# A change to a kernel

A Trainium2 kernel in raw Bass. Each change is traced through the code before it is run; then its result is given, and at the end why.

## The inputs

From the reference program:

~~~python
kernel_name = 'mk_macaron_d1_jaxref_r8_7475c8'
~~~

The reference program's inputs, by name, type and shape:

~~~text
L0_attn_x: float32 [2, 512, 256]
L0_attn_Wq: float32 [256, 128]
L0_attn_Wk: float32 [256, 128]
L0_attn_Wkg1: float32 [256, 16]
L0_attn_Wkg2: float32 [16, 128]
L0_attn_bkg2: float32 [128]
L0_attn_Wv: float32 [256, 256]
L0_attn_Wg: float32 [256, 256]
L0_attn_bg: float32 [256]
L0_attn_Wo: float32 [256, 256]
L0_attn_ln1_w: float32 [256]
L0_attn_ln2_w: float32 [256]
L0_attn_W1: float32 [256, 704]
L0_attn_W3: float32 [256, 704]
L0_attn_W2: float32 [704, 256]
L0_ffn_weight: float32 [256, 256]
L0_ffn_bias: float32 [256]
~~~

## The kernel

This version passes the check below. Parts that the changes do not touch are left out, as marked.

~~~python
from contextlib import ExitStack
import numpy as np
import concourse.bass as bass
from concourse import mybir
F32 = mybir.dt.float32
F32R = mybir.dt.float32r
BF16 = mybir.dt.bfloat16
I32 = mybir.dt.int32
ALU = mybir.AluOpType
ACT = mybir.ActivationFunctionType
AX = mybir.AxisListType
P = 128
B, L, D = 2, 512, 256
KC = D // P
NT = L // P
H = 16
KD = D // 2 // H
HD = D // H
RANK = 16
HID = 704
NH = 6
LAST = HID - (NH - 1) * P
OCT = P // H
QMAX, QMIN = 127.0, -128.0
ROUND = 12582912.0
EPS = 1e-5
NORMALIZER = 16.0
KSCALE = float(D // H) ** -0.5
STAGES = 3
VB = 10
VG = 2
AHEAD = 6
PIECES = [("v0", 256), ("v1", 256), ("k", 256), ("q", 256), ("g0", 256), ("g1", 256)]
FULL = HID - LAST
PIECES2 = [("o", 512), ("w1a", FULL), ("w3a", FULL), ("w1b", FULL), ("w3b", FULL), ("wl", 4 * LAST),
           ("w2a", 768), ("w2b", 768)]
def schedule():
    def norm(b):
        yield ("quant", 1, b, 0)
        if b == 0:
            yield ("wquant",)
        yield ("quant", 1, b, 1)
        for j in range(2):
            yield ("ffn", 1, b, j)
            yield ("norm1", b, j)
        for j in range(2):
            yield ("xnT", 1, b, j)
    def prologue(b):
        yield from norm(b)
        yield ("v", b, 0)
        yield ("v", b, 1)
        yield ("z", b)
        yield ("k", b)
        yield ("decay", b)
        yield ("q", b)
        yield ("g", b, 0)
        yield ("g", b, 1)
    def attention_out(b):
        yield ("mean", b)
        yield ("silug", b)
        yield ("var", b)
        yield ("gate", b)
        for j in range(2):
            yield ("wo", b, j)
            yield ("norm2", b, j)
        for j in range(2):
            yield ("xnT", 2, b, j)
    def mlp(b):
        for n in range(NH):
            yield ("up", b, n)
        yield ("down", b, 0)
        yield ("quant", 2, b, 0)
        yield ("down", b, 1)
        yield ("ffn", 2, b, 0)
        yield ("quant", 2, b, 1)
        yield ("ffn", 2, b, 1)
    def scans(b, side, most):
        for d in range(AHEAD):
            yield ("kv", b, d)
        for d in range(HD):
            if d + AHEAD < HD:
                yield ("kv", b, d + AHEAD)
            yield ("scan", b, d)
            if d == OCT:
                yield ("ocopy", b, 0)
            for _ in range(most[d]):
                n = next(side, None)
                if n:
                    yield n
        yield ("ocopy", b, 1)
    s = [("split", p) for p, _ in PIECES]
    s += [("consts",), ("gatew",)]
    s += list(prologue(0))
    pieces2 = iter([("split", p) for p, _ in PIECES2])
    for i, n in enumerate(scans(0, prologue(1), [1] * HD)):
        s.append(n)
        if n[0] == "scan" and n[2] % 2:
            n = next(pieces2, None)
            if n:
                s.append(n)
    s += [n for n in prologue(1) if n not in s]
    s += list(pieces2)
    late = list(mlp(0))
    side = iter(list(attention_out(0)) + late[:MLP_EARLY])
    s += list(scans(1, side, [1] * HD))
    s += list(side)
    late, other = iter(late[MLP_EARLY:]), attention_out(1)
    for n in other:
        s.append(n)
        m = next(late, None)
        if m:
            s.append(m)
    s += list(late)
    s += list(mlp(1))
    return s
MLP_EARLY = 4
SCHEDULE = schedule()
def nth(*stage):
    same = [s for s in SCHEDULE if s[0] == stage[0]]
    return same.index(stage) + 1
def bank_plan():
    uses, turn = [], 0
    def take(key, numbers):
        nonlocal turn
        uses.append((key, numbers[turn % len(numbers)]))
        turn += 1
    for s in SCHEDULE:
        kind = s[0]
        after = kind in ("mean", "var", "wo", "up", "down") or kind in ("quant", "ffn", "xnT") and s[1] == 2
        b = s[2] if kind in ("quant", "ffn", "xnT") else s[1] if len(s) > 1 else 0
        free = [0, 1, 6, 7] if after and b == 0 else [0, 1, 2, 3, 6, 7] if after else [6, 7] if b else [6, 7, 4, 5]
        if kind == "wquant":
            take(("wqT",), free)
            take(("ws",), free)
        elif kind == "gatew":
            take(("lowT",), free)
            take(("low",), free)
        elif kind in ("quant", "ffn", "xnT", "v", "k", "mean", "var", "wo", "down", "z"):
# ... lines 139 to 143 left out
        elif kind == "q":
            uses.append((s, (0, 2)[b]))
        elif kind == "up":
            if s[2] < NH - 1:
                take(("upa", *s[1:]), free)
                take(("upb", *s[1:]), free)
            else:
                take(("upab", b), free)
        elif kind == "scan" and s[2] % OCT == 0:
            uses.append((("o", b, s[2] // OCT), 4 + s[2] // OCT))
    plan, fills, last = {}, [0] * 8, [None] * 8
    for key, number in uses:
        fills[number] += 1
        plan[key] = (number, fills[number], last[number])
        last[number] = key
    return plan
PLAN = bank_plan()
def macaron_block(nc, x, Wq, Wk, Wkg1, Wkg2, bkg2, Wv, Wg, bg, Wo, ln1_w, ln2_w, W1, W3, W2,
                  ffn_weight, ffn_bias, out):
    ctx = ExitStack()
    with ctx:
        def sb(name, shape, dt=F32):
            return ctx.enter_context(nc.sbuf_tensor(name, shape, dt))
        def sem(name):
            return ctx.enter_context(nc.semaphore(name))
# ... lines 169 to 182 left out
        kv = sb("kv", [P, VB, L])
# ... lines 184 to 193 left out
        stage = sb("stage", [P, STAGES, 768])
        W = {}
# ... lines 196 to 198 left out
        ident_bf = sb("ident_bf", [P, P], BF16)
        ones = sb("ones", [P, P])
        headmean = sb("headmean", [P, P])
        pick = sb("pick", [P, 2, 32])
# ... lines 203 to 207 left out
        half_bias = sb("half_bias", [P, D])
        kg1 = sb("kg1", [P, KC, RANK])
        kg1T = sb("kg1T", [RANK, KC, P])
        kg2 = sb("kg2", [RANK, P])
        bz = sb("bz", [P, 1])
        bgc = sb("bgc", [P, 2])
        lnw = sb("lnw", [P, 2, KC])
# ... lines 215 to 219 left out
        var = sb("var", [P, B, NT])
# ... lines 221 to 228 left out
        bank = [ctx.enter_context(nc.psum_tensor(f"bank{i}", [P, L], F32)) for i in range(8)]
        v_dram = nc.dram_tensor("v_dram", (B, D, L), F32).ap()
        filled = [sem(f"filled{i}") for i in range(8)]
        x_loaded = [sem(f"x_loaded{i}") for i in range(B)]
        centered = sem("centered")
        staged = [sem(f"staged{i}") for i in range(STAGES)]
        stage_hi = sem("stage_hi")
        stage_lo = sem("stage_lo")
        w_loaded = sem("w_loaded")
        small_loaded = sem("small_loaded")
        kg_loaded = sem("kg_loaded")
        const_step = sem("const_step")
        wq_ready = sem("wq_ready")
        wqT_ready = sem("wqT_ready")
        diag_ready = sem("diag_ready")
        ws_ready = sem("ws_ready")
        kg1T_ready = sem("kg1T_ready")
# ... lines 246 to 250 left out
        matrices_ready = sem("matrices_ready")
        moments_ready = sem("moments_ready")
# ... lines 253 to 262 left out
        xq_ready = sem("xq_ready")
        xqT_ready = sem("xqT_ready")
        xn_ready = sem("xn_ready")
        xT_hi_ready = sem("xT_hi_ready")
        xT_lo_ready = sem("xT_lo_ready")
        v_ready = sem("v_ready")
        v_stored = sem("v_stored")
        v_spread = [sem(f"v_spread{i}") for i in range(VB // VG)]
        k_ready = sem("k_ready")
        abs_ready = sem("abs_ready")
        min_ready = sem("min_ready")
        ln_ready = sem("ln_ready")
        ffn_read = sem("ffn_read")
        lnvar_ready = sem("lnvar_ready")
# ... lines 277 to 280 left out
        qs_ready = sem("qs_ready")
        summed = sem("summed")
        o_ready = sem("o_ready")
# ... lines 284 to 343 left out
        def to_fill(eng, key):
            number, _, former = PLAN[key]
            if former:
                eng.wait_ge(*read_by(former))
            return bank[number], filled[number]
        def complete(eng, key):
            number, fills, _ = PLAN[key]
            eng.wait_ge(filled[number], fills)
            return bank[number]
# ... lines 353 to 380 left out
        ALLP = PIECES + PIECES2
        COLS = dict(ALLP)
        PIECE_NO = {name: i for i, (name, _) in enumerate(ALLP)}
        def piece_views(name, split, source):
            if name in ("g0", "g1"):
                return (split.rearrange("p (d h) -> p d h", h=H), source.rearrange("p (h d) -> p d h", d=HD))
            return split, source
        def piece_dma(eng, name):
            i = PIECE_NO[name]
            slot = i % STAGES
            if i >= STAGES:
                eng.wait_ge(stage_hi, i - STAGES + 1)
                eng.wait_ge(stage_lo, i - STAGES + 1)
            for col, src, parts in piece_source(name):
                dst = stage[parts, slot, col:col + int(np.prod(src.shape[1:]))]
                if len(src.shape) == 3:
                    dst = dst.rearrange("p (k n) -> p k n", k=src.shape[1])
                eng.dma_start(dst, src).then_inc(staged[slot], 16)
        def staged_count(name):
            i = PIECE_NO[name]
            return 16 * sum(len(piece_source(ALLP[j][0])) for j in range(i % STAGES, i + 1, STAGES))
        block = ctx.enter_context(nc.Block())
        @block.sync
        def _(sync):
            for j in range(2):
                sync.dma_start(x_in[:, 2 * j:2 * j + 2, :],
                               x[0, j * D:j * D + D, :].rearrange("(i p) c -> p i c", p=P)).then_inc(x_loaded[j], 16)
            for p, _ in PIECES[:STAGES]:
                piece_dma(sync, p)
            for s in SCHEDULE:
                if s[0] == "split":
                    i = PIECE_NO[s[1]] + STAGES
                    if i < len(ALLP):
                        piece_dma(sync, ALLP[i][0])
                elif s[0] == "norm1" and s[1] == 0:
                    j = s[2]
                    sync.wait_ge(centered, j + 1)
                    sync.wait_ge(xb_ready, j + 1)
                    sync.dma_start(x_in[:, 2 * j:2 * j + 2, :],
                                   x[1, j * D:j * D + D, :].rearrange("(i p) c -> p i c", p=P)
                                   ).then_inc(x_loaded[j], 16)
                elif s[0] == "v":
                    _, b, t = s
                    sync.wait_ge(v_ready, nth(*s))
                    sync.dma_start(v_dram[b, t * P:t * P + P, :], v_sb[:, t, :]).then_inc(v_stored, 16)
                elif s[0] == "kv" and s[2] % VG == 0:
                    _, b, d = s
                    n = b * HD + d
                    sync.wait_ge(v_stored, 32 * (b + 1))
                    if n >= VB:
                        sync.wait_ge(summed, n - VB + VG)
                    src = v_dram[b].rearrange("(h d) t -> h d t", d=HD)
                    for c in range(VG):
                        sync.dma_start(kv[:, (n + c) % VB, :], src[:, d + c, :].unsqueeze(1).broadcast_to([H, KD, L])
                                       ).then_inc(v_spread[n // VG % (VB // VG)], 16)
                elif s[0] == "ffn" and s[1] == 2:
                    _, _, b, j = s
                    sync.wait_ge(y_ready, 2 * b + j + 1)
                    sync.dma_start(out[b, j * D:j * D + D, :].rearrange("(i p) c -> p i c", p=P), y_sb[:, j, :, :]
                                   ).then_inc(stored[j], 16)
            for j in range(2):
                sync.wait_ge(stored[j], 16 * B)
        @block.gpsimd
        def _(pool):
            pool.memset(ident[:, :], 0.0).then_inc(const_step, 1)
            pool.wait_ge(const_step, 1)
            pool.affine_select(out=ident[:, :], in_=ident[:, :], compare_op=ALU.not_equal, fill=1.0,
                               base=0, pattern=[[-1, P]], channel_multiplier=1).then_inc(const_step, 1)
            pool.memset(half_exp[:, :, :], -0.5).then_inc(const_step, 1)
            pool.memset(ones[:, :], 1.0).then_inc(const_step, 1)
            pool.memset(epsc[:, :], EPS).then_inc(const_step, 1)
            pool.memset(pick[:, :, :], 0.0).then_inc(const_step, 1)
            pool.wait_ge(const_step, 6)
            pool.tensor_copy(ident_bf[:, :], ident[:, :]).then_inc(const_step, 1)
            pool.wait_ge(small_loaded, 16 * 8)
            pool.tensor_scalar(half_bias[:, :], half_bias[:, :], 0.5, 0.0, ALU.mult, ALU.add).then_inc(const_step, 1)
            pool.wait_ge(const_step, 8)
            steps = 0
            def step():
                nonlocal steps
                steps += 1
                return steps
            for s in SCHEDULE:
# ... lines 464 to 473 left out
                elif s[0] == "quant":
                    _, st, b, j = s
                    tiles = slice(2 * j, 2 * j + 2)
                    bias = half_bias[:, :].unsqueeze(1).broadcast_to([P, 2, D])
                    if st == 1:
                        pool.wait_ge(x_loaded[j], 16 * (b + 1))
                        pool.tensor_tensor(x1[:, b, tiles, :], x_in[:, tiles, :], bias, ALU.add).then_inc(xb_ready, 1)
                    else:
                        pool.wait_ge(x2_ready, 2 * b + j + 1)
                        pool.tensor_tensor(xin[:, b, tiles, :], x1[:, b, tiles, :], bias, ALU.add
                                           ).then_inc(x2b_ready, 1)
                    pool.wait_ge(moments_ready, nth(*s))
                    pool.tensor_scalar(var[:, b, tiles], mv[:, b, tiles, 1], 1.0, EPS, ALU.mult, ALU.add
                                       ).then_inc(pool_step, 1)
                    pool.wait_ge(pool_step, step())
                    pool.tensor_tensor(var[:, b, tiles], var[:, b, tiles], half_exp[:, 0, :], ALU.pow
                                       ).then_inc(pool_step, 1)
                    pool.wait_ge(pool_step, step())
                    pool.tensor_tensor(xs[:, b, tiles], amax[:, b, tiles], var[:, b, tiles], ALU.mult
                                       ).then_inc(pool_step, 1)
                    pool.wait_ge(pool_step, step())
                    pool.tensor_scalar(xs[:, b, tiles], xs[:, b, tiles], 1.0 / QMAX, 1e-12, ALU.mult, ALU.max
                                       ).then_inc(xs_ready, 1)
                elif s[0] == "norm1":
                    _, b, j = s
                    tiles = slice(2 * j, 2 * j + 2)
                    pool.wait_ge(nvar_ready, 2 * b + j + 1)
                    pool.tensor_tensor(nrs[:, b, j, :, :], nvar[:, b, j, :, :], half_exp[:, :, :], ALU.pow
                                       ).then_inc(nrs_ready, 1)
                    pool.wait_ge(nrs_ready, 2 * b + j + 1)
                    pool.tensor_tensor(nmr[:, b, tiles], mv[:, b, tiles, 0], nrs[:, b, j, 0, :], ALU.mult
                                       ).then_inc(pool_step, 1)
                    pool.wait_ge(pool_step, step())
                    pool.tensor_scalar(nmr[:, b, tiles], nmr[:, b, tiles], -1.0, 0.0, ALU.mult, ALU.add
                                       ).then_inc(nmr_ready, 1)
                elif s[0] == "kv":
                    _, b, d = s
                    n = b * HD + d
                    group = n // VG
                    pool.wait_ge(k_ready, b + 1)
                    pool.wait_ge(v_spread[group % (VB // VG)], 16 * VG * (group // (VB // VG) + 1))
                    pool.tensor_tensor(kv[:, n % VB, :], kv[:, n % VB, :], k_sb[:, b, :], ALU.mult
                                       ).then_inc(kv_ready, 1)
                elif s[0] == "gate":
                    b = s[1]
                    pool.wait_ge(g_ready, 2 * b + 2)
                    pool.wait_ge(osq_ready, 2 * b + 2)
                    for t in range(2):
                        pool.tensor_tensor(oc[:, t, :], oc[:, t, :], gs[:, b, t, :], ALU.mult).then_inc(sg_ready, 1)
                elif s[0] == "norm2":
                    _, b, j = s
                    tiles = slice(2 * j, 2 * j + 2)
                    pool.wait_ge(ssum_ready, NT * b + 2 * j + 2)
                    pool.tensor_scalar(mrs[:, b, tiles], ssum[:, b, tiles], 1.0 / D, EPS, ALU.mult, ALU.add
                                       ).then_inc(pool_step, 1)
                    pool.wait_ge(pool_step, step())
# ... lines 530 to 542 left out
                                       ).then_inc(h_lo_ready, 1)
                    if n == NH - 1:
                        pool.wait_ge(h_lo_ready, i + 1)
        @block.scalar
        def _(act):
            act.dma_start(w_in[:, :, :], ffn_weight.rearrange("(j p) c -> p j c", p=P)).then_inc(w_loaded, 16)
            act.dma_start(half_bias[:, :], ffn_bias.unsqueeze(0).broadcast_to([P, D])).then_inc(small_loaded, 16)
            act.dma_start(kg1[:, :, :], Wkg1.rearrange("(k p) n -> p k n", p=P)).then_inc(kg_loaded, 16)
            act.dma_start(kg2[:, :], Wkg2).then_inc(kg_loaded, 16)
            act.dma_start(bz[:, :], bkg2.unsqueeze(1)).then_inc(small_loaded, 16)
            for i, w in enumerate((ln1_w, ln2_w)):
                for k in range(KC):
                    act.dma_start(lnw[:, i, k:k + 1], w[k * P:k * P + P].unsqueeze(1)).then_inc(small_loaded, 16)
            for t in range(2):
                src = bg.rearrange("(h d) -> d h", d=HD)[t * OCT:t * OCT + OCT, :]
                act.dma_start(bgc[:, t:t + 1], src.unsqueeze(2), allow_slow_non_contiguous=True).then_inc(small_loaded, 16)
            steps = 0
            act.preload_act_table_set("natural_log_exp_and_others")
            for s in SCHEDULE:
                if s[0] == "split":
                    name = s[1]
                    i, cols = PIECE_NO[name], COLS[name]
# ... lines 565 to 580 left out
                elif s[0] == "quant":
# ... lines 582 to 586 left out
                    act.activation(xqT[:, :, j * D:j * D + D], pb[:, 0:D].bitcast(BF16).rearrange(
                        "p (k n) -> p k n", k=KC), ACT.Copy).then_inc(xqT_ready, 1)
                elif s[0] == "norm1":
                    _, b, j = s
# ... lines 591 to 594 left out
                                       bias=nmr[:, b, i:i + 1]).then_inc(xin_ready, 1)
                elif s[0] == "xnT":
                    _, st, b, j = s
                    n = nth(*s)
                    pb = complete(act, s)
                    if n == 1:
                        act.wait_ge(small_loaded, 16 * 8)
                    if n > 2 and j == 0:
                        complete(act, [("g", 0, 1), ("g", 1, 1), ("upab", 0)][(n - 1) // 2 - 1])
                    for k in range(KC):
                        act.activation(xT_hi[:, k, j * D:j * D + D], pb[:, k * D:k * D + D], ACT.Identity,
                                       scale=lnw[:, st - 1, k:k + 1]).then_inc(xT_hi_ready, 1)
                elif s[0] == "v":
                    _, b, t = s
# ... lines 609 to 612 left out
                elif s[0] == "z":
                    b = s[1]
                    pb = complete(act, s)
                    if b:
                        act.wait_ge(gl_ready, 1)
                        act.preload_act_table_set("natural_log_exp_and_others")
                    act.activation(lg[:, :], pb[:, :], ACT.Abs, bias=bz[:, :]).then_inc(abs_ready, 1)
                    act.wait_ge(abs_ready, b + 1)
                    act.activation(lg[:, :], lg[:, :], ACT.Exp, scale=-1.0).then_inc(scalar_step, 1)
# ... lines 622 to 643 left out
                elif s[0] == "ocopy":
                    _, b, t = s
                    act.wait_ge(summed, b * HD + (t + 1) * OCT)
                    if b:
                        act.wait_ge(oT_lo_ready, 2 * b)
                    act.activation(oc[:, t, :], bank[4 + t][:, :], ACT.Copy).then_inc(o_ready, 1)
                elif s[0] == "mean":
                    b = s[1]
# ... lines 652 to 694 left out
        def _(pe):
            def product3(dst, lhs, rhs, first, last):
                pe.matmul(dst, lhs[0], rhs[0], start=first, stop=False)
                pe.matmul(dst, lhs[0], rhs[1], start=False, stop=False)
                return pe.matmul(dst, lhs[1], rhs[0], start=False, stop=last)
            def project(key, pieces):
                pb, full = to_fill(pe, key)
                for k in range(KC):
                    mm = product3(pb[:, :], pieces[k], (xT_hi[:, k, :], xT_lo[:, k, :]), k == 0, k == KC - 1)
                mm.then_inc(full, 1)
            def both(name, a, b):
                return (W[name][0][:, a:b], W[name][1][:, a:b])
            for s in SCHEDULE:
                if s[0] == "wquant":
                    pe.wait_ge(wq_ready, 1)
                    pb, full = to_fill(pe, ("wqT",))
                    t = pb[:, 0:D].bitcast(BF16).rearrange("p (k n) -> p k n", k=KC)
                    for k in range(KC):
                        for j in range(2):
                            mm = pe.transpose(t[:, k, j * P:j * P + P], wq_bf[:, j, k * P:k * P + P], ident_bf[:, :])
                    mm.then_inc(full, 1)
                    pe.wait_ge(diag_ready, 2)
                    pb, full = to_fill(pe, ("ws",))
                    pe.matmul(pb[:, 0:D], ones[:, :], wdiag[:, :, :].rearrange("p j n -> p (j n)"),
                              start=True, stop=True).then_inc(full, 1)
                elif s[0] == "gatew":
                    pe.wait_ge(const_step, 7)
                    pe.wait_ge(kg_loaded, 32)
                    pb, full = to_fill(pe, ("lowT",))
                    for k in range(KC):
                        mm = pe.transpose(pb[0:RANK, k * P:k * P + P], kg1[:, k, :], ident[:, :])
                    mm.then_inc(full, 1)
                    pe.wait_ge(kg1T_ready, 1)
                    pb, full = to_fill(pe, ("low",))
                    for k in range(KC):
                        mm = pe.matmul(pb[:, k * P:k * P + P], kg1T[:, k, :], kg2[:, :], start=True, stop=True)
                    mm.then_inc(full, 1)
                elif s[0] == "quant":
                    _, st, b, j = s
                    pe.wait_ge(xq_ready, nth(*s))
                    pb, full = to_fill(pe, s)
                    t = pb[:, 0:D].bitcast(BF16).rearrange("p (k n) -> p k n", k=KC)
# ... lines 737 to 741 left out
                elif s[0] == "ffn":
                    _, st, b, j = s
                    pe.wait_ge(xqT_ready, nth("quant", st, b, j))
                    pe.wait_ge(wqT_ready, 1)
                    pb, full = to_fill(pe, s)
# ... lines 747 to 752 left out
                elif s[0] == "xnT":
                    _, st, b, j = s
                    pe.wait_ge(xn_ready, nth(*s))
                    pb, full = to_fill(pe, s)
                    for k in range(KC):
# ... lines 758 to 761 left out
                elif s[0] == "v":
                    _, b, t = s
                    if t == 0:
                        pe.wait_ge(xT_lo_ready, 2 * nth("xnT", 1, b, 1))
                    pe.wait_ge(stage_lo, PIECE_NO[f"v{t}"] + 1)
                    project(s, [both(f"v{t}", k * P, k * P + P) for k in range(KC)])
                elif s[0] == "z":
                    pe.wait_ge(gw_lo_ready, 1)
                    project(s, [both("gw", k * P, k * P + P) for k in range(KC)])
                elif s[0] in ("q", "k"):
                    pe.wait_ge(stage_lo, PIECE_NO[s[0]] + 1)
                    project(s, [both(s[0], k * P, k * P + P) for k in range(KC)])
                elif s[0] == "g":
                    _, b, t = s
                    pe.wait_ge(stage_lo, PIECE_NO["g1"] + 1)
                    project(s, [both(f"g{k}", t * P, t * P + P) for k in range(KC)])
                elif s[0] == "scan":
                    _, b, scan = s
                    for d in [scan - 1] * (scan > 0) + [scan] * (scan == HD - 1):
                        n = b * HD + d
                        t, c = divmod(d, OCT)
                        j, par = divmod(c, 2)
                        if n == 0:
                            pe.wait_ge(matrices_ready, 3)
                        if c == 0 and b:
                            pe.wait_ge(o_ready, 2 * (b - 1) + t + 1)
                        pe.wait_ge(qs_ready, n + 1)
                        pe.matmul(bank[4 + t][32 * j:32 * j + 32, :], pick[:, par, :], kv[:, n % VB, :],
                                  start=(par == 0), stop=(par == 1), tile_position=(0, 32 * j)).then_inc(summed, 1)
                elif s[0] == "mean":
                    b = s[1]
                    pb, full = to_fill(pe, s)
                    for t in range(2):
                        pe.wait_ge(o_ready, 2 * b + t + 1)
                        mm = pe.matmul(pb[:, :], headmean[:, :], oc[:, t, :], start=(t == 0), stop=(t == 1))
                    mm.then_inc(full, 1)
                elif s[0] == "var":
                    b = s[1]
                    pb, full = to_fill(pe, s)
# ... lines 801 to 817 left out
                elif s[0] == "up":
                    _, b, n = s
                    if n == 0:
                        pe.wait_ge(xT_lo_ready, 2 * nth("xnT", 2, b, 1))
                        pe.wait_ge(stage_lo, PIECE_NO["w3b"] + 1)
                    if n < NH - 1:
# ... lines 824 to 849 left out
        def _(dve):
            steps = 0
            def step():
                nonlocal steps
                steps += 1
                return steps
            def moments(src, b, j):
                for c in range(2):
                    ins = dve.bn_stats(stats[:, 2 * j + c, :], src[:, 2 * j + c, :])
                ins.then_inc(vector_step, 1)
                dve.wait_ge(vector_step, step())
                for c in range(2):
                    ins = dve.bn_aggr(mv[:, b, 2 * j + c, :], stats[:, 2 * j + c, :])
                ins.then_inc(vector_step, 1)
                dve.wait_ge(vector_step, step())
            for s in SCHEDULE:
                if s[0] == "wquant":
# ... lines 867 to 882 left out
                    dve.wait_ge(vector_step, step())
                    dve.tensor_scalar(wq_bf[:, :, :], w_in[:, :, :], ROUND, None, ALU.subtract).then_inc(wq_ready, 1)
                    dve.wait_ge(const_step, 2)
                    for j in range(2):
                        dve.tensor_scalar(wdiag[:, j, :], ident[:, :], wst[:, 2 + j:3 + j], None, ALU.mult
# ... lines 888 to 893 left out
                elif s[0] == "consts":
                    dve.wait_ge(const_step, 6)
                    dve.tensor_reduce(headmean[:, 0:H], ident[:, :].rearrange("p (m h) -> p h m", h=H), AX.X, ALU.add
                                      ).then_inc(vector_step, 1)
# ... lines 898 to 901 left out
                    dve.wait_ge(vector_step, step())
                    dve.tensor_copy(headmean[:, 0:H], headmean[:, H:2 * H]).then_inc(matrices_ready, 1)
                    for par in range(2):
                        dve.tensor_reduce(pick[:, par, par * H:par * H + H],
                                          ident[:, :].rearrange("p (h r) -> p h r", r=KD), AX.X, ALU.add
                                          ).then_inc(matrices_ready, 1)
                elif s[0] == "quant":
                    _, st, b, j = s
# ... lines 910 to 919 left out
                    ins.then_inc(centered, 1)
                    dve.wait_ge(centered, nth(*s))
                    dve.tensor_reduce(amax[:, b, tiles], cen[:, tiles, :], AX.X, ALU.max, apply_absolute_value=True
                                      ).then_inc(moments_ready, 1)
                    dve.wait_ge(moments_ready, nth(*s))
                    dve.reciprocal(inv[:, b, tiles], amax[:, b, tiles]).then_inc(vector_step, 1)
                    dve.wait_ge(vector_step, step())
# ... lines 927 to 939 left out
                elif s[0] == "ffn":
                    _, st, b, j = s
                    pb = complete(dve, s)
                    dve.wait_ge(ws_ready, 1)
                    dve.wait_ge(xs_ready, nth(*s))
                    if st == 1 and b:
                        dve.wait_ge(x1_ready, j + 1)
# ... lines 947 to 955 left out
                    ins.then_inc(ffn_read, 1)
                    dve.wait_ge(ffn_read, nth(*s))
                    tiles = slice(2 * j, 2 * j + 2)
                    if st == 1:
                        dve.wait_ge(xb_ready, 2 * b + j + 1)
                        dve.tensor_tensor(x1[:, b, tiles, :], x1[:, b, tiles, :], y_sb[:, j, :, :], ALU.add
                                          ).then_inc(x1_ready, 1)
                    else:
                        dve.wait_ge(x2b_ready, 2 * b + j + 1)
                        dve.tensor_tensor(y_sb[:, j, :, :], xin[:, b, tiles, :], y_sb[:, j, :, :], ALU.add
                                          ).then_inc(y_ready, 1)
                elif s[0] == "norm1":
                    _, b, j = s
                    tiles = slice(2 * j, 2 * j + 2)
                    dve.wait_ge(x1_ready, 2 * b + j + 1)
                    moments(x1[:, b, :, :], b, j)
                    dve.tensor_scalar(nvar[:, b, j, 0, :], mv[:, b, tiles, 1], EPS, None, ALU.add)
                    dve.tensor_scalar(nvar[:, b, j, 1, :], mv[:, b, tiles, 1], 1.0 + EPS, EPS * EPS,
                                      ALU.mult, ALU.add).then_inc(nvar_ready, 1)
                    dve.wait_ge(nrs_ready, 2 * b + j + 1)
                    for c in range(2):
                        i = 2 * j + c
                        ins = dve.tensor_scalar(nrm[:, i, :], x1[:, b, i, :], mv[:, b, i, 0:1],
                                                nrs[:, b, j, 1, c:c + 1], ALU.subtract, ALU.mult)
                    ins.then_inc(xn_ready, 1)
                elif s[0] == "xnT":
                    _, st, b, j = s
                    n = nth(*s)
                    pb = complete(dve, s)
# ... lines 985 to 990 left out
                elif s[0] == "decay":
# ... lines 992 to 995 left out
                    dve.wait_ge(abs_ready, b + 1)
                    dve.tensor_scalar(lm[:, :], pb[:, :], bz[:, :], 0.0, ALU.add, ALU.min).then_inc(min_ready, 1)
                    dve.wait_ge(min_ready, b + 1)
                    dve.wait_ge(ln_ready, b + 1)
                    dve.tensor_tensor(lm[:, :], lm[:, :], lg[:, :], ALU.subtract).then_inc(gl_ready, 1)
                elif s[0] == "scan":
# ... lines 1002 to 1009 left out
                    if d:
                        before = kv[:, (n - 1) % VB, :]
                        dve.wait_ge(scanned, n)
                        dve.tensor_tensor(before, before, query[:, :], ALU.mult).then_inc(qs_ready, 1)
                    if d == HD - 1:
                        dve.wait_ge(scanned, n + 1)
                        dve.tensor_tensor(slot, slot, query[:, :], ALU.mult).then_inc(qs_ready, 1)
                elif s[0] == "mean":
                    b = s[1]
# ... lines 1019 to 1064 left out
_INS = ['L0_attn_x', 'L0_attn_Wq', 'L0_attn_Wk', 'L0_attn_Wkg1', 'L0_attn_Wkg2', 'L0_attn_bkg2', 'L0_attn_Wv',
        'L0_attn_Wg', 'L0_attn_bg', 'L0_attn_Wo', 'L0_attn_ln1_w', 'L0_attn_ln2_w', 'L0_attn_W1', 'L0_attn_W3',
        'L0_attn_W2', 'L0_ffn_weight', 'L0_ffn_bias']
def kernel(**inputs):
# ... lines 1069 to 1072 left out
    for name in _INS:
        a = np.ascontiguousarray(inputs[name])
        arrays[name] = a
        args.append(nc.dram_tensor(name, a.shape, mybir.dt.from_np(a.dtype), kind="ExternalInput").ap())
    out = nc.dram_tensor("out", (B, L, D), F32, kind="ExternalOutput").ap()
# ... lines 1078 to 1081 left out
~~~

## The check

Each version is built for the chip and then run in the instruction-level simulator with its race detector on. The run must end, and the outputs must be finite and agree with the reference within bounds. A version can fail by a data race, a semaphore race, a deadlock, NaN or inf, wrong values, a read of memory that it has not written, or a refusal by the build. The simulator fills memory that was never written with NaN and refuses most reads of bytes that still belong to an earlier tile.

## Change 1, to the kernel above

~~~diff
--- before.py
+++ after.py
@@ -28,25 +28,26 @@
 KSCALE = float(D // H) ** -0.5
 STAGES = 3
 VB = 10
-VG = 2
-AHEAD = 6
+AHEAD = 5
 PIECES = [("v0", 256), ("v1", 256), ("k", 256), ("q", 256), ("g0", 256), ("g1", 256)]
 FULL = HID - LAST
 PIECES2 = [("o", 512), ("w1a", FULL), ("w3a", FULL), ("w1b", FULL), ("w3b", FULL), ("wl", 4 * LAST),
            ("w2a", 768), ("w2b", 768)]
+PE_FIRST = ("ffn", "xnT", "v", "z", "k", "q", "g", "mean", "var", "wo", "up", "down")
 def schedule():
-    def norm(b):
+    def prologue(b):
         yield ("quant", 1, b, 0)
         if b == 0:
             yield ("wquant",)
         yield ("quant", 1, b, 1)
+        if b == 0:
+            yield ("gatew",)
         for j in range(2):
             yield ("ffn", 1, b, j)
+            yield ("moments", b, j)
             yield ("norm1", b, j)
         for j in range(2):
             yield ("xnT", 1, b, j)
-    def prologue(b):
-        yield from norm(b)
         yield ("v", b, 0)
         yield ("v", b, 1)
         yield ("z", b)
@@ -74,46 +75,59 @@
         yield ("ffn", 2, b, 0)
         yield ("quant", 2, b, 1)
         yield ("ffn", 2, b, 1)
-    def scans(b, side, most):
+    s, held = [], []
+    def emit(stage):
+        if stage[0] in PE_FIRST:
+            s.append(("pe", *stage))
+            s.extend(held)
+            held[:] = [stage]
+        else:
+            s.extend(held)
+            held.clear()
+            s.append(stage)
+    def scans(b, sides):
         for d in range(AHEAD):
-            yield ("kv", b, d)
+            s.append(("kv", b, d))
         for d in range(HD):
             if d + AHEAD < HD:
-                yield ("kv", b, d + AHEAD)
-            yield ("scan", b, d)
-            if d == OCT:
-                yield ("ocopy", b, 0)
-            for _ in range(most[d]):
+                s.append(("kv", b, d + AHEAD))
+            s.append(("scan", b, d))
+            for side in sides:
                 n = next(side, None)
                 if n:
-                    yield n
-        yield ("ocopy", b, 1)
-    s = [("split", p) for p, _ in PIECES]
-    s += [("consts",), ("gatew",)]
-    s += list(prologue(0))
-    pieces2 = iter([("split", p) for p, _ in PIECES2])
-    for i, n in enumerate(scans(0, prologue(1), [1] * HD)):
-        s.append(n)
-        if n[0] == "scan" and n[2] % 2:
-            n = next(pieces2, None)
-            if n:
-                s.append(n)
-    s += [n for n in prologue(1) if n not in s]
-    s += list(pieces2)
-    late = list(mlp(0))
-    side = iter(list(attention_out(0)) + late[:MLP_EARLY])
-    s += list(scans(1, side, [1] * HD))
-    s += list(side)
-    late, other = iter(late[MLP_EARLY:]), attention_out(1)
-    for n in other:
-        s.append(n)
-        m = next(late, None)
-        if m:
-            s.append(m)
-    s += list(late)
-    s += list(mlp(1))
+                    emit(n)
+            if d >= LAG:
+                s.append(("sum", b, d - LAG))
+            if d == OCT + LAG:
+                s.append(("ocopy", b, 0))
+        for d in range(HD - LAG, HD):
+            s.append(("sum", b, d))
+        s.append(("ocopy", b, 1))
+    for p, _ in PIECES:
+        emit(("split", p))
+    emit(("consts",))
+    for n in prologue(0):
+        emit(n)
+    side = prologue(1)
+    pieces2 = iter([n for p, _ in PIECES2 for n in (None, ("split", p))])
+    scans(0, [side, pieces2])
+    for n in side:
+        emit(n)
+    for n in pieces2:
+        if n:
+            emit(n)
+    first = iter(list(attention_out(0)) + list(mlp(0)))
+    scans(1, [first])
+    second = iter(list(attention_out(1)) + list(mlp(1)))
+    for n in first:
+        emit(n)
+        n = next(second)
+        emit(n)
+    for n in second:
+        emit(n)
+    s.extend(held)
     return s
-MLP_EARLY = 4
+LAG = 2
 SCHEDULE = schedule()
 def nth(*stage):
     same = [s for s in SCHEDULE if s[0] == stage[0]]
@@ -125,6 +139,10 @@
         uses.append((key, numbers[turn % len(numbers)]))
         turn += 1
     for s in SCHEDULE:
+        if s[0] == "pe":
+            s = s[1:]
+        elif s[0] in PE_FIRST:
+            continue
         kind = s[0]
         after = kind in ("mean", "var", "wo", "up", "down") or kind in ("quant", "ffn", "xnT") and s[1] == 2
         b = s[2] if kind in ("quant", "ffn", "xnT") else s[1] if len(s) > 1 else 0
@@ -149,7 +167,7 @@
                 take(("upb", *s[1:]), free)
             else:
                 take(("upab", b), free)
-        elif kind == "scan" and s[2] % OCT == 0:
+        elif kind == "sum" and s[2] % OCT == 0:
             uses.append((("o", b, s[2] // OCT), 4 + s[2] // OCT))
     plan, fills, last = {}, [0] * 8, [None] * 8
     for key, number in uses:
@@ -236,6 +254,7 @@
         stage_lo = sem("stage_lo")
         w_loaded = sem("w_loaded")
         small_loaded = sem("small_loaded")
+        bias_loaded = sem("bias_loaded")
         kg_loaded = sem("kg_loaded")
         const_step = sem("const_step")
         wq_ready = sem("wq_ready")
@@ -267,7 +286,7 @@
         xT_lo_ready = sem("xT_lo_ready")
         v_ready = sem("v_ready")
         v_stored = sem("v_stored")
-        v_spread = [sem(f"v_spread{i}") for i in range(VB // VG)]
+        v_spread = [sem(f"v_spread{i}") for i in range(VB)]
         k_ready = sem("k_ready")
         abs_ready = sem("abs_ready")
         min_ready = sem("min_ready")
@@ -423,16 +442,15 @@
                     _, b, t = s
                     sync.wait_ge(v_ready, nth(*s))
                     sync.dma_start(v_dram[b, t * P:t * P + P, :], v_sb[:, t, :]).then_inc(v_stored, 16)
-                elif s[0] == "kv" and s[2] % VG == 0:
+                elif s[0] == "kv":
                     _, b, d = s
                     n = b * HD + d
                     sync.wait_ge(v_stored, 32 * (b + 1))
                     if n >= VB:
-                        sync.wait_ge(summed, n - VB + VG)
-                    src = v_dram[b].rearrange("(h d) t -> h d t", d=HD)
-                    for c in range(VG):
-                        sync.dma_start(kv[:, (n + c) % VB, :], src[:, d + c, :].unsqueeze(1).broadcast_to([H, KD, L])
-                                       ).then_inc(v_spread[n // VG % (VB // VG)], 16)
+                        sync.wait_ge(summed, n - VB + 1)
+                    src = v_dram[b].rearrange("(h d) t -> h d t", d=HD)[:, d, :]
+                    sync.dma_start(kv[:, n % VB, :], src.unsqueeze(1).broadcast_to([H, KD, L])
+                                   ).then_inc(v_spread[n % VB], 16)
                 elif s[0] == "ffn" and s[1] == 2:
                     _, _, b, j = s
                     sync.wait_ge(y_ready, 2 * b + j + 1)
@@ -452,7 +470,16 @@
             pool.memset(pick[:, :, :], 0.0).then_inc(const_step, 1)
             pool.wait_ge(const_step, 6)
             pool.tensor_copy(ident_bf[:, :], ident[:, :]).then_inc(const_step, 1)
-            pool.wait_ge(small_loaded, 16 * 8)
+            pool.dma_start(kg1[:, :, :], Wkg1.rearrange("(k p) n -> p k n", p=P)).then_inc(kg_loaded, 16)
+            pool.dma_start(kg2[:, :], Wkg2).then_inc(kg_loaded, 16)
+            pool.dma_start(bz[:, :], bkg2.unsqueeze(1)).then_inc(small_loaded, 16)
+            for i, w in enumerate((ln1_w, ln2_w)):
+                pool.dma_start(lnw[:, i, :], w.rearrange("(k p) -> p k", p=P), allow_slow_non_contiguous=True
+                               ).then_inc(small_loaded, 16)
+            for t in range(2):
+                pool.dma_start(bgc[:, t:t + 1], bg.rearrange("(h d) -> d h", d=HD)[t * OCT:t * OCT + OCT, :].unsqueeze(2),
+                               allow_slow_non_contiguous=True).then_inc(small_loaded, 16)
+            pool.wait_ge(bias_loaded, 16)
             pool.tensor_scalar(half_bias[:, :], half_bias[:, :], 0.5, 0.0, ALU.mult, ALU.add).then_inc(const_step, 1)
             pool.wait_ge(const_step, 8)
             steps = 0
@@ -482,7 +509,10 @@
                         pool.wait_ge(x2_ready, 2 * b + j + 1)
                         pool.tensor_tensor(xin[:, b, tiles, :], x1[:, b, tiles, :], bias, ALU.add
                                            ).then_inc(x2b_ready, 1)
-                    pool.wait_ge(moments_ready, nth(*s))
+                elif s[:2] == ("pe", "ffn"):
+                    _, _, st, b, j = s
+                    tiles = slice(2 * j, 2 * j + 2)
+                    pool.wait_ge(moments_ready, nth(*s[1:]))
                     pool.tensor_scalar(var[:, b, tiles], mv[:, b, tiles, 1], 1.0, EPS, ALU.mult, ALU.add
                                        ).then_inc(pool_step, 1)
                     pool.wait_ge(pool_step, step())
@@ -494,7 +524,7 @@
                     pool.wait_ge(pool_step, step())
                     pool.tensor_scalar(xs[:, b, tiles], xs[:, b, tiles], 1.0 / QMAX, 1e-12, ALU.mult, ALU.max
                                        ).then_inc(xs_ready, 1)
-                elif s[0] == "norm1":
+                elif s[0] == "moments":
                     _, b, j = s
                     tiles = slice(2 * j, 2 * j + 2)
                     pool.wait_ge(nvar_ready, 2 * b + j + 1)
@@ -509,18 +539,17 @@
                 elif s[0] == "kv":
                     _, b, d = s
                     n = b * HD + d
-                    group = n // VG
                     pool.wait_ge(k_ready, b + 1)
-                    pool.wait_ge(v_spread[group % (VB // VG)], 16 * VG * (group // (VB // VG) + 1))
+                    pool.wait_ge(v_spread[n % VB], 16 * (n // VB + 1))
                     pool.tensor_tensor(kv[:, n % VB, :], kv[:, n % VB, :], k_sb[:, b, :], ALU.mult
                                        ).then_inc(kv_ready, 1)
-                elif s[0] == "gate":
+                elif s[0] == "var":
                     b = s[1]
                     pool.wait_ge(g_ready, 2 * b + 2)
                     pool.wait_ge(osq_ready, 2 * b + 2)
                     for t in range(2):
                         pool.tensor_tensor(oc[:, t, :], oc[:, t, :], gs[:, b, t, :], ALU.mult).then_inc(sg_ready, 1)
-                elif s[0] == "norm2":
+                elif s[0] == "wo":
                     _, b, j = s
                     tiles = slice(2 * j, 2 * j + 2)
                     pool.wait_ge(ssum_ready, NT * b + 2 * j + 2)
@@ -546,16 +575,7 @@
         @block.scalar
         def _(act):
             act.dma_start(w_in[:, :, :], ffn_weight.rearrange("(j p) c -> p j c", p=P)).then_inc(w_loaded, 16)
-            act.dma_start(half_bias[:, :], ffn_bias.unsqueeze(0).broadcast_to([P, D])).then_inc(small_loaded, 16)
-            act.dma_start(kg1[:, :, :], Wkg1.rearrange("(k p) n -> p k n", p=P)).then_inc(kg_loaded, 16)
-            act.dma_start(kg2[:, :], Wkg2).then_inc(kg_loaded, 16)
-            act.dma_start(bz[:, :], bkg2.unsqueeze(1)).then_inc(small_loaded, 16)
-            for i, w in enumerate((ln1_w, ln2_w)):
-                for k in range(KC):
-                    act.dma_start(lnw[:, i, k:k + 1], w[k * P:k * P + P].unsqueeze(1)).then_inc(small_loaded, 16)
-            for t in range(2):
-                src = bg.rearrange("(h d) -> d h", d=HD)[t * OCT:t * OCT + OCT, :]
-                act.dma_start(bgc[:, t:t + 1], src.unsqueeze(2), allow_slow_non_contiguous=True).then_inc(small_loaded, 16)
+            act.dma_start(half_bias[:, :], ffn_bias.unsqueeze(0).broadcast_to([P, D])).then_inc(bias_loaded, 16)
             steps = 0
             act.preload_act_table_set("natural_log_exp_and_others")
             for s in SCHEDULE:
@@ -598,7 +618,7 @@
                     n = nth(*s)
                     pb = complete(act, s)
                     if n == 1:
-                        act.wait_ge(small_loaded, 16 * 8)
+                        act.wait_ge(small_loaded, 16 * 5)
                     if n > 2 and j == 0:
                         complete(act, [("g", 0, 1), ("g", 1, 1), ("upab", 0)][(n - 1) // 2 - 1])
                     for k in range(KC):
@@ -705,6 +725,10 @@
             def both(name, a, b):
                 return (W[name][0][:, a:b], W[name][1][:, a:b])
             for s in SCHEDULE:
+                if s[0] == "pe":
+                    s = s[1:]
+                elif s[0] in PE_FIRST:
+                    continue
                 if s[0] == "wquant":
                     pe.wait_ge(wq_ready, 1)
                     pb, full = to_fill(pe, ("wqT",))
@@ -775,19 +799,18 @@
                     _, b, t = s
                     pe.wait_ge(stage_lo, PIECE_NO["g1"] + 1)
                     project(s, [both(f"g{k}", t * P, t * P + P) for k in range(KC)])
-                elif s[0] == "scan":
-                    _, b, scan = s
-                    for d in [scan - 1] * (scan > 0) + [scan] * (scan == HD - 1):
-                        n = b * HD + d
-                        t, c = divmod(d, OCT)
-                        j, par = divmod(c, 2)
-                        if n == 0:
-                            pe.wait_ge(matrices_ready, 3)
-                        if c == 0 and b:
-                            pe.wait_ge(o_ready, 2 * (b - 1) + t + 1)
-                        pe.wait_ge(qs_ready, n + 1)
-                        pe.matmul(bank[4 + t][32 * j:32 * j + 32, :], pick[:, par, :], kv[:, n % VB, :],
-                                  start=(par == 0), stop=(par == 1), tile_position=(0, 32 * j)).then_inc(summed, 1)
+                elif s[0] == "sum":
+                    _, b, d = s
+                    n = b * HD + d
+                    t, c = divmod(d, OCT)
+                    j, par = divmod(c, 2)
+                    if n == 0:
+                        pe.wait_ge(matrices_ready, 3)
+                    if c == 0 and b:
+                        pe.wait_ge(o_ready, 2 * (b - 1) + t + 1)
+                    pe.wait_ge(qs_ready, n + 1)
+                    pe.matmul(bank[4 + t][32 * j:32 * j + 32, :], pick[:, par, :], kv[:, n % VB, :],
+                              start=(par == 0), stop=(par == 1), tile_position=(0, 32 * j)).then_inc(summed, 1)
                 elif s[0] == "mean":
                     b = s[1]
                     pb, full = to_fill(pe, s)
@@ -964,7 +987,7 @@
                         dve.wait_ge(x2b_ready, 2 * b + j + 1)
                         dve.tensor_tensor(y_sb[:, j, :, :], xin[:, b, tiles, :], y_sb[:, j, :, :], ALU.add
                                           ).then_inc(y_ready, 1)
-                elif s[0] == "norm1":
+                elif s[0] == "moments":
                     _, b, j = s
                     tiles = slice(2 * j, 2 * j + 2)
                     dve.wait_ge(x1_ready, 2 * b + j + 1)
@@ -972,6 +995,8 @@
                     dve.tensor_scalar(nvar[:, b, j, 0, :], mv[:, b, tiles, 1], EPS, None, ALU.add)
                     dve.tensor_scalar(nvar[:, b, j, 1, :], mv[:, b, tiles, 1], 1.0 + EPS, EPS * EPS,
                                       ALU.mult, ALU.add).then_inc(nvar_ready, 1)
+                elif s[0] == "norm1":
+                    _, b, j = s
                     dve.wait_ge(nrs_ready, 2 * b + j + 1)
                     for c in range(2):
                         i = 2 * j + c
~~~

### Trace

1. The hunks, in order.
 - Constants and `schedule()`: `VG` is removed, `AHEAD` goes from 6 to 5, `LAG` is 2, and `PE_FIRST` stages get a `("pe", ...)` twin with the consumer held back. `gatew` moves after `quant 1,0,1`. `moments` and `sum` stages are new.
 - `bank_plan`: takes are keyed at the pe twin, and "o" at `sum`.
 - Semaphores: `bias_loaded` is new and `v_spread` becomes ten semaphores.
 - Sync: one kv DMA per d.
 - Pool prologue: it issues the kg1, kg2, bz, lnw and bgc DMAs and waits on `bias_loaded`.
 - Pool stages: the variance chain goes to `("pe","ffn")`, norm1 to `moments`, gate to `var`, norm2 to `wo`.
 - Act: its small DMAs are gone, and the count becomes `16 * 5`.
 - PE: twins are taken and bare consumers skipped; `sum` is its own stage.
 - DVE: `norm1` is split into `moments` and `norm1`.

2. Held consumers. Can PE wait on a consumer that is never emitted in time? `emit` for a PE_FIRST stage appends the twin, then `s.extend(held)`, so the previous consumer follows at once. PE `v0` waits for xT_lo of `xnT 1,b,1`, whose consumer is at the latest the very next entry and needs only an earlier twin. At the end of prologue(0) `g 0,1` is held, and `quant 1,1,0` at d = 0 releases it. After prologue(1) `g 1,1` is held until `mean 0` at d = 0 of scans(1); kv and scan need k, decay and q, all emitted. No cycle appears.

3. kv ring. For n = 0..9 sync has no wait on `summed`. n = 10 (emitted at d = 5) waits `summed >= 1`, so sum 0, emitted at d = 2. n = 16 waits for 7, and n = 31 for 22, which is sum 21 (b = 1, d = 5), emitted at d = 7; kv 31 is emitted at d = 10. Pool waits `16 * (n // VB + 1)` on slot n % 10: n = 0 gives 16, n = 10 gives 32, n = 31 gives 64 on slot 1. Each slot has one DMA in flight, because the next waits for the sum of the former. Closed.

4. Sum and ocopy. `sum d-LAG` follows scan d. The product for d-1 is made at scan d, so it is earlier in the list. `ocopy b,0` at d = 10 waits for 8 sums; sum 7 is at d = 9. `sum 1,0` waits `o_ready >= 1` and `sum 1,8` waits for 2. At d = 14 and 15 the trailing loop covers sums 14 and 15. Banks 4 and 5 before sum 0 and sum 8 hold, on a turn count of six takes before `ffn`, v0 and v1 (the branch that sets g's bank is left out). Sum 0 follows v_ready through v_stored, v_spread, kv_ready and qs_ready. Closed.

5. Loads. `small_loaded` gets bz (1), lnw (2) and bgc (2), so 5 × 16 = 80, matching `16 * 5`. kg_loaded gets two, and PE waits for 32. `half_bias` is ordered by `bias_loaded` 16. `lnw[:, i, :]` is [128, 2] and the rearranged source is also [128, 2], with the slow flag. The Trainium skill's page on DMA allows plain DMAs from GpSimd and wants the full count, which these waits give. Closed.

6. Pool's variance chain at `("pe","ffn")`. Could `moments` overwrite mv before pool reads it? DVE `moments` waits `x1_ready`, which DVE's own ffn raises after `dve.wait_ge(xs_ready, nth(*s))`, and xs follows pool's read. The nth of ffn equals that of quant: both run 1,0,0; 1,0,1; 1,1,0; 1,1,1; 2,0,0; and so on, also in the interleaved tail, since `first` ends before the second mlp begins. Closed.

7. `var` and `wo` on pool. `var` still waits g_ready and osq_ready; silug and the mean consumer are earlier in the list. `wo` waits for `ssum_ready`; its producer is left out, but only a ffn consumer can lie between wo and norm2, and that needs the pool's earlier `("pe","ffn")` work. No cycle.

8. Moved `gatew`: which waits travel with it? On PE it held `pe.wait_ge(const_step, 7)`. Formerly PE's order was gatew, quant 1,0,0, wquant, and so on, so that wait stood in front of every use of `ident_bf`. Its writer is `pool.tensor_copy(ident_bf[:, :], ident[:, :]).then_inc(const_step, 1)`, the seventh increment. Now PE's order is quant 1,0,0; wquant; quant 1,0,1; gatew.

9. Does anything else order the copy before the transposes? In `wquant`, PE has `pe.wait_ge(wq_ready, 1)`, then `to_fill` on wqT, then `pe.transpose(t[...], wq_bf[...], ident_bf[:, :])`. wqT is bank 7's first take, so `former` is None and no wait follows. wq_ready comes from DVE, whose printed waits on pool's constants are `const_step, 6` in `consts`, and `const_step, 2` after wq_ready. Six is met by `pick`'s memset; the copy is issued after pool's own wait for 6. So DVE's chain says nothing about increment 7.

10. The quant twin on PE. `quant` is not in PE_FIRST, so it runs at its own place. Printed: `pe.wait_ge(xq_ready, nth(*s))`, `to_fill` with no former in bank 6, and the bf16 view. The transposes after it are left out; by the bf16 view they also want an identity. xq_ready comes from DVE: centered, amax, reciprocal, with x_in as input. Its printed lines have no pool producer; some lines between are left out. Pool's `xb_ready` comes after `const_step, 8`, but DVE's first printed wait on it is in ffn, later than PE's wquant.

11. Could timing protect it? Pool copies 128 columns early, while DVE must wait for x and weight loads, so the bytes are probably there and values would be right. That is not an order: engines synchronise only through semaphores, as the Trainium skill's architecture page says. The detector sees a pool write and a PE read of `ident_bf` with no path between. `ones` for `ws` is different: increment 4 lies under DVE's wait for 6, which `diag_ready` passes on.

12. Other uses of moved waits. PE's gatew reads `ident` after the wait for 7, still in place. bz, bgc and lnw on act come after xnT's first wait for 80; DVE's bz in `decay` follows `abs_ready`. These close.

13. Weighing. The ring, the lagged sums, the load counts and the twin order hold. The one fault found is the lost `const_step` 7 wait before the first transposes through `ident_bf`: it is met very early, at quant 1,0,0 or wqT. Only an unseen wait in the quant lines could cover it. The forecast is an unordered read of `ident_bf` by TensorE against the pool's copy, reported as a data race.

Verdict before the run: it fails with a data race (chance of passing: 24 in 100).

### Result

The version failed with a data race.

~~~text
RaceCondition: Single-core race (core 0)
READ(ident_bf) without proper synchronization with prior op WRITE(ident_bf) which is Pool instruction #12, but this READ is only synchronized with Pool instructions through #11.
Prior Instruction I-232 :  PL TensorCopy wait:S[const_step]>=6 out=[dt.bfloat16@ident_bf_set:[[128, 128], [1, 128]]] in=[dt.float32@ident_set:[[128, 128], [1, 128]]]  update:S[const_step]++1
Current Instruction I-806 :  PE Matmult wait:S[xq_ready]>=1 out=[dt.bfloat16@bank6_set:[[1024, 128], [1, 128]]] in=[dt.bfloat16@ident_bf_set:[[128, 128], [1, 128]], dt.bfloat16@xq_set:[[1024, 128], [1, 128]]] start_tensor_calc=True stop_tensor_calc=True is_transpose=True tile_size=(128, 128) tile_position=(0, 0) 
~~~

## Trying a fix

Steps 8 and 10 found this: I-232 is the pool's `tensor_copy` into `ident_bf`, seventh increment of `const_step`; I-806 is PE's quant transpose into bank6, waiting only for `xq_ready` >= 1. That orders Pool through #11, not #12. PE needs the wait for 7 before its loop.

~~~diff
--- before.py
+++ after.py
@@ -725,4 +725,5 @@
             def both(name, a, b):
                 return (W[name][0][:, a:b], W[name][1][:, a:b])
+            pe.wait_ge(const_step, 7)
             for s in SCHEDULE:
                 if s[0] == "pe":
~~~

One wait ahead of PE's loop covers the quant and wqT transposes and every later use of `ident_bf`. It cannot deadlock: increments 1 to 7 come before the pool's wait on `bias_loaded` and need nothing from PE. Increment 8 stood beside the same wait in the passing version. The remaining risk is a second race that the first stop hid, in moved stages whose lines are partly left out. Chance of passing: 82 in 100.

The patched version passed the check.

The run confirms that one wait for 7 ahead of PE's loop removes the race and that no later check fails; the patched version was not run on a chip. It cures the fault and keeps the whole change. PE's first stage in the loop is already quant 1,0,0, which reads `ident_bf`, so no printed overlap is given up. The same wait in `gatew` is now redundant.

## Why change 1 failed

Engines run independently and only a semaphore orders them (the Trainium skill's architecture page). Before the change, `("gatew",)` preceded `prologue(0)`, so its wait stood ahead of every transpose on PE and protected stages that have no wait of their own for the copy. A chip has the same gap. Stale `ident_bf` would give a wrong transpose, though the copy's early place makes a loss unlikely; not run.

The trace in hindsight. Steps 8 and 9 decided it, and both hold: the wait moved behind quant 1,0,0 and `wquant`, and DVE's wait for 6 does not cover the copy. The kv waits of 1, 7 and 22, slot counts 32 and 64, and loads 5 × 16 = 80 also hold on a recount. Step 10 rested on left-out quant lines; the message settles them. Step 11's timing remark was a guess. Steps 4 and 7 leaned on left-out lines for g's bank and `ssum_ready`; the patched version, which keeps those parts, passed, which settles them for the check.

To carry over. When a schedule stage is moved later on an engine, list the waits inside it and find every earlier stage on that engine that relied on them; here the wait for `const_step` 7 in `gatew` also guarded the `ident_bf` transposes.
